# A change to a kernel

A Trainium2 kernel in raw Bass. Each change is traced through the code before it is run; then its result is given, and at the end why.

## The inputs

From the reference program:

~~~python
kernel_name = 'mk_seq_postln_d1_jaxref_r8_8682ca'
_drawn_inputs = setup_inputs
def setup_inputs(seed: int=0):
    np.random.seed(seed)
    _w = jnp.asarray
    def _L0_attn_setup():
        import jax, jax.numpy as jnp
        import numpy as np
        import math
        B, T, E = (1, 256, 128)
        H = 16
        D = E // H
        L = 64
        key = jax.random.key(seed)
        ks = jax.random.split(key, 7)
        s = lambda fan: 1.0 / math.sqrt(fan)
        return {'hidden_states': jax.random.normal(ks[0], (B, T, E), dtype=jnp.float32), 'Wq': jax.random.normal(ks[1], (E, E), dtype=jnp.float32) * s(E), 'Wk_down': jax.random.normal(ks[2], (L, E), dtype=jnp.float32) * s(E), 'Wv_down': jax.random.normal(ks[3], (L, E), dtype=jnp.float32) * s(E), 'q_to_latent': jax.random.normal(ks[4], (H, D, L), dtype=jnp.float32) * s(D), 'v_up': jax.random.normal(ks[5], (H, L, D), dtype=jnp.float32) * s(L), 'Wout': jax.random.normal(ks[6], (E, E), dtype=jnp.float32) * s(E)}
    _L0_attn_in = _L0_attn_setup()
    def _L0_ffn_setup():
        import jax, jax.numpy as jnp
        import numpy as np
        B, S, D = (4, 256, 128)
        E, H, TOP_K = (8, 256, 2)
        key = jax.random.key(seed)
        k_x, k_g, k_w1, k_w2, k_w3 = jax.random.split(key, 5)
        s_d = 1.0 / np.sqrt(D)
        s_h = 1.0 / np.sqrt(H)
        return {'x': jax.random.normal(k_x, (B, S, D), dtype=jnp.float32), 'w_gate': jax.random.normal(k_g, (D, E), dtype=jnp.float32) * s_d, 'w1': jax.random.normal(k_w1, (E, D, H), dtype=jnp.float32) * s_d, 'w3': jax.random.normal(k_w3, (E, D, H), dtype=jnp.float32) * s_d, 'w2': jax.random.normal(k_w2, (E, H, D), dtype=jnp.float32) * s_h}
    _L0_ffn_in = _L0_ffn_setup()
    _d = {'L0_attn_hidden_states': _L0_attn_in['hidden_states'], 'L0_attn_Wq': _L0_attn_in['Wq'], 'L0_attn_Wk_down': _L0_attn_in['Wk_down'], 'L0_attn_Wv_down': _L0_attn_in['Wv_down'], 'L0_attn_q_to_latent': _L0_attn_in['q_to_latent'], 'L0_attn_v_up': _L0_attn_in['v_up'], 'L0_attn_Wout': _L0_attn_in['Wout'], 'L0_ffn_w_gate': _L0_ffn_in['w_gate'], 'L0_ffn_w1': _L0_ffn_in['w1'], 'L0_ffn_w3': _L0_ffn_in['w3'], 'L0_ffn_w2': _L0_ffn_in['w2']}
    _x0 = _d['L0_attn_hidden_states']
    _d['L0_attn_hidden_states'] = jax.random.normal(jax.random.fold_in(jax.random.key(seed), 1), (16, 512, 128), dtype=_x0.dtype)
    del _x0
    return _d
def setup_inputs(seed=0):
    import zlib
    import numpy as np
    out = dict(_drawn_inputs(seed))
    spreads = {}
    factors = {}
    for name, (base, spread) in spreads.items():
        noise = np.random.default_rng([zlib.crc32(name.encode()), seed]).standard_normal(out[name].shape)
        drawn = base * np.exp(spread * noise) if base else spread * noise
        out[name] = jnp.asarray(drawn.astype(out[name].dtype))
    for name, factor in factors.items():
        out[name] = (out[name] * factor).astype(out[name].dtype)
    return out
~~~

## The kernel

This version passes the check below. Parts that the changes do not touch are left out, as marked.

~~~python
import concourse.bass as bass
from concourse import mybir
from contextlib import ExitStack
FP32 = mybir.dt.float32
BF16 = mybir.dt.bfloat16
INT32 = mybir.dt.int32
UINT32 = mybir.dt.uint32
ALU = mybir.AluOpType
ACT = mybir.ActivationFunctionType
AX = mybir.AxisListType
P = 128
NEG = -1e30
EPS = 1e-5
PARTS = 3
Q_ROWS = [(0, 0, 3), (3, 1, 2), (5, 2, 1)]
K_ROWS = [(0, 0, 3), (3, 0, 2), (5, 0, 1)]
SLOTS = 6
MAX_ROW = 96
STACK = 3
class Batch:
    def __init__(self, turns, off, count):
        self.turns, self.off, self.count = turns, off, count
        self.num = turns * STACK + off
        self.buf = off % STACK
        self.round = turns + off // STACK
    def plus(self, k):
        return Batch(self.turns, self.off + k, self.count)
    @property
    def exists(self):
        return not isinstance(self.num, int) or 0 <= self.num < self.count
def wait(eng, sem, value):
    if not isinstance(value, int) or value > 0:
        eng.wait_ge(sem, value)
def wait_apart(eng, sem, value, passed):
    if not isinstance(value, int):
        eng.wait_ge(sem, value)
        eng.sem_inc(passed, 1)
    elif value > 0:
        eng.wait_ge(sem, value)
def over_batches(eng, count, step):
    full_from, full_to = 3, count - 2
    turns = (full_to - full_from) // STACK
    for b in range(-2, full_from):
        step(Batch(0, b, count))
    if turns:
        with eng.Fori(0, turns) as i:
            for u in range(STACK):
                step(Batch(i, full_from + u, count))
    for b in range(full_from + turns * STACK, count + 2):
        step(Batch(0, b, count))
def build(nc, hidden, Wq, Wk_down, Wv_down, q_to_latent, v_up, Wout, w_gate, w1, w3, w2, out):
    B, T, E = hidden.shape
    H, D, L = q_to_latent.shape
    TT = T // P
    QUAD = 4
    QUADS = H // QUAD
    HP = QUAD // 2
    EB = 10
    MB = EB // 2
    CT = 32
    SC = float(L) ** -0.5
    X = w_gate.shape[1]
    TOP = 2
    F = w1.shape[2]
    FC = F // P
    TOKENS = B * T
    REGION = TOKENS + P
    ROW = E + 2
    SPARE = X * REGION
    JOBS = -(-(TOP * TOKENS + X * (P - 1)) // P)
    JOBS += JOBS % 2
    NOWHERE = float(4 * TOKENS)
    xs_dram = nc.dram_tensor("expert_rows", (SPARE + P, ROW), FP32, kind="Internal").ap()
    y_dram = nc.dram_tensor("expert_results", (TOP * TOKENS, E), FP32, kind="Internal").ap()
    x1_dram = nc.dram_tensor("x1", (TOKENS, E), FP32, kind="Internal").ap()
    keep = ExitStack()
    base = keep.enter_context(nc.sbuf_tensor("next_row", [P, X], FP32))
    ident = keep.enter_context(nc.sbuf_tensor("ident", [P, P], FP32))
    eps_col = keep.enter_context(nc.sbuf_tensor("eps_col", [P, 1], FP32))
    region0 = keep.enter_context(nc.sbuf_tensor("region0", [P, X], FP32))
    job_x = keep.enter_context(nc.sbuf_tensor("job_x", [1, JOBS], INT32))
    job_row = keep.enter_context(nc.sbuf_tensor("job_row", [1, JOBS], INT32))
    probs = keep.enter_context(nc.sbuf_tensor("probs", [P, 2, EB, T], FP32))
# ... lines 84 to 86 left out
    with ctx:
        def sb(name, shape, dt=FP32):
            return ctx.enter_context(nc.sbuf_tensor(name, shape, dt))
        def ps(name, shape, dt=FP32):
            return ctx.enter_context(nc.psum_tensor(name, shape, dt))
        def sem(name):
            return ctx.enter_context(nc.semaphore(name))
        def sems(name, n):
            return [sem(f"{name}{i}") for i in range(n)]
        def dram(name, shape, dt=FP32):
            return nc.dram_tensor(name, shape, dt, kind="Internal").ap()
# ... lines 98 to 112 left out
        woutT = sb("woutT", [P, E])
        x_in = sb("x_in", [P, STACK, TT, E])
        x_res = sb("x_res", [P, STACK, TT, E])
        xT = sb("xT", [P, T])
        qk_parts = [sb("q_parts", [P, PARTS, T], BF16), sb("k_parts", [P, PARTS, T], BF16)]
        qk_rest = [sb("q_rest", [P, T]), sb("k_rest", [P, T])]
        q_stack = [sb(f"q_stack{i}", [P, H, T], BF16) for i in range(STACK)]
        k_stack = [sb(f"k_stack{i}", [P, H, T], BF16) for i in range(STACK)]
        v_aug = sb("v_aug", [P, STACK, TT * H * 2 * D + CT - 2 * D])
        part_max = sb("part_max", [P, QUADS * HP, 5, 4])
        row_max = sb("row_max", [P, H, TT])
# ... lines 124 to 138 left out
        before = sb("before", [P, P], BF16)
# ... lines 140 to 170 left out
        padding = sb("padding", [P, ROW])
        values_flat = v_aug[0:1].rearrange("p s n -> p (s n)")
        probs_flat = probs[0:1, 1].rearrange("p k t -> p (k t)")
        past_end, inside, first = [a.rearrange("p (j x) -> p j x", x=X) for a in (
# ... lines 175 to 181 left out
        s_const = sem("constants_made")
        s_wt = sem("weight_product_done")
        s_wc = sem("weight_copied")
        s_zero = sems("stacks_cleared", STACK)
        s_vones = sem("v_ones_made")
        s_xin = sems("x_in_loaded", STACK)
        s_xres = sems("x_res_loaded", STACK)
        s_xt = sem("x_transposed")
        s_xtc = sem("xT_copied")
        s_proj = sem("q_or_k_projected")
# ... lines 192 to 234 left out
        s_rr = sem("ranks_read")
        s_ro = sem("row_step")
        s_im = sem("image_doubled")
        s_rows = sem("rows_made")
        s_sct = sem("rows_scattered")
        s_pl = sem("plan_step")
        s_padi = sem("padding_rows_known")
        s_pad = sem("padding_stored")
        s_ew = sem("expert_weights_loaded")
        WEIGHTS = 8 * 16
        def exps(b, g, k):
            return (b.num * QUADS + g) * EB + k + 1
        def maxes(b, g, k):
            return (b.num * QUADS + g) * MB + k + 1
        TRI = 6
        def quad(b, g):
            return b.num * QUADS + g
        NX = STACK
        x_dram = hidden.rearrange("b (i p) e -> b p i e", p=P)
        x1_v = x1_dram.rearrange("(b i p) e -> b p i e", p=P, i=TT)
        def clear_stacks(eng, i):
            for n, stack in enumerate((q_stack[i], k_stack[i])):
                eng.memset(stack[:].rearrange("p h t -> p (h t)").bitcast(FP32), 0.0).then_inc(s_zero[i], 1)
            eng.wait_ge(s_zero[i], 2)
            eng.memset(k_stack[i][MAX_ROW:P], 1.0).then_inc(s_zero[i], 1)
            eng.wait_ge(s_zero[i], 3)
        block = ctx.enter_context(nc.Block())
        @block.sync
        def _(sp):
            sp.dma_start(wq_nat[:], Wq).then_inc(s_w, 16)
            sp.dma_start(wout_nat[:], Wout).then_inc(s_w, 16)
            sp.dma_start(qtl_nat[:], q_to_latent.rearrange("h d l -> (h d) l")).then_inc(s_w, 16)
            sp.dma_start(wkd[:], Wk_down).then_inc(s_w, 16)
            sp.dma_start(wg[:], w_gate).then_inc(s_w, 16)
            sp.dma_start(wvd[:], Wv_down).then_inc(s_w, 16)
            sp.dma_start(vup[:, 0:H // 2], v_up[0:H // 2].rearrange("h l d -> l h d")).then_inc(s_w, 16)
            sp.dma_start(vup[:, H // 2:H], v_up[H // 2:H].rearrange("h l d -> l h d")).then_inc(s_w, 16)
            def store_parts(b, w):
                sp.wait_ge(s_parts, 2 * b.num + w + 1)
                for p in range(PARTS):
                    sp.dma_start(parts_dram[w][b.buf][p].rearrange("d h t -> h d t"), qk_parts[w][:, p, :])\
                      .then_inc(s_pst[w][b.buf], 16)
            def load_stack(b, w):
                parts, rows, stack = parts_dram[w][b.buf], (Q_ROWS, K_ROWS)[w], (q_stack, k_stack)[w][b.buf]
                sp.wait_ge(s_pst[w][b.buf], PARTS * 16 * (b.round + 1))
                sp.wait_ge(s_zero[b.buf], 3)
                wait(sp, s_sc, exps(b.plus(-STACK), QUADS - 1, EB - 1))
                for first, part, n in rows:
                    dst = stack[first * D:(first + n) * D].rearrange("p h t -> p (h t)")
                    if w == 0:
                        src = parts[part:part + 1].rearrange("o d h t -> o d (h t)").broadcast_to([n, D, H * T])
                    else:
                        src = parts[part:part + n].rearrange("o d h t -> (o d) (h t)")
                    sp.dma_start(dst, src).then_inc(s_stk[b.buf], 16)
            def step(b):
                done, prev, nxt, far = b.plus(-2), b.plus(-1), b.plus(1), b.plus(2)
                if far.exists:
                    wait(sp, s_xt, far.num - STACK + 1)
                    sp.dma_start(x_in[:, far.buf], x_dram[far.num]).then_inc(s_xin[far.buf], 16)
                if prev.exists:
                    sp.dma_start(x_res[:, prev.buf], x_dram[prev.num]).then_inc(s_xres[prev.buf], 16)
                if done.exists:
                    sp.wait_ge(s_x1, done.num + 1)
                    sp.dma_start(x1_v[done.num], image[:, :, 0, 0:E]).then_inc(s_out, 16)
                if far.exists:
                    store_parts(far, 0)
                if prev.exists:
                    sp.wait_ge(s_oc, quad(prev, QUADS - 1) + 1)
                    dst = heads_dram[prev.buf].rearrange("(g q) r t -> q r g t", q=QUAD)
                    for q in range(QUAD):
                        sp.dma_start(dst[q], heads_out[CT * q:CT * q + D + 1]).then_inc(s_hd[prev.buf], 16)
                if far.exists:
                    load_stack(far, 0)
                if prev.exists:
                    sp.wait_ge(s_hd[prev.buf], QUAD * 16 * (prev.round + 1))
                    wait(sp, s_ht, prev.num)
                    sp.dma_start(denom[:], heads_dram[prev.buf][:, D, :].rearrange("h (c t) -> h c t", c=D))\
                      .then_inc(s_nd[prev.buf], 16)
                    sp.dma_start(numer[:], heads_dram[prev.buf][:, 0:D, :]).then_inc(s_nd[prev.buf], 16)
                if far.exists:
                    store_parts(far, 1)
                    load_stack(far, 1)
                if prev.exists:
                    sp.wait_ge(s_rd, prev.num + 1)
                    sp.dma_start(recip_dram[prev.buf].rearrange("h (c t) -> h c t", c=D), rden[:])\
                      .then_inc(s_rst[prev.buf], 16)
                    sp.wait_ge(s_rst[prev.buf], 16 * (prev.round + 1))
                    sp.dma_start(rden_all[:],
                                 recip_dram[prev.buf].rearrange("h (o t) -> h o t", o=1).broadcast_to([H, D, T]))\
                      .then_inc(s_rl[prev.buf], 16)
                if nxt.exists:
                    sp.wait_ge(s_nmp, nxt.num + 1)
                    for p in range(PARTS):
                        sp.dma_start(q_stack[nxt.buf][MAX_ROW + p:MAX_ROW + p + 1].rearrange("o h (i t) -> o (h i) t", i=TT),
                                     max_parts[:, p, :]).then_inc(s_nmd[nxt.buf], 16)
            over_batches(sp, B, step)
            sp.wait_ge(s_pv, QUADS * B)
# ... lines 332 to 344 left out
        def _(pool):
# ... lines 346 to 349 left out
                               pattern=[[-1, P]], channel_multiplier=1).then_inc(s_const, 1)
            pool.affine_select(out=ahead[:], in_=ahead[:], compare_op=ALU.is_ge, fill=NEG, base=0,
                               pattern=[[0, 2], [-1, P]], channel_multiplier=1).then_inc(s_const, 1)
            pool.wait_ge(s_const, 4)
            pool.tensor_copy(ident_bf[:], ident[:]).then_inc(s_const, 1)
            pool.memset(eps_col[:], EPS).then_inc(s_const, 1)
            pool.memset(ones_bf[:], 1.0).then_inc(s_const, 1)
            pool.memset(tmp_f[:], 1.0).then_inc(s_const, 1)
            pool.iota(iota_i[:], pattern=[[1, X]], base=0, channel_multiplier=0).then_inc(s_const, 1)
            pool.iota(dest_i[:], pattern=[[P, TT], [TOKENS, TOP]], base=0, channel_multiplier=1).then_inc(s_const, 1)
            pool.wait_ge(s_const, 10)
            pool.affine_select(out=tmp_f[:], in_=tmp_f[:], compare_op=ALU.is_gt, fill=0.0, base=0,
                               pattern=[[1, P]], channel_multiplier=-1).then_inc(s_const, 1)
            pool.wait_ge(s_const, 11)
            pool.tensor_copy(before[:], tmp_f[:]).then_inc(s_const, 1)
            pool.iota(iota_ji[:], pattern=[[1, JOBS]], base=0, channel_multiplier=0).then_inc(s_const, 1)
            pool.memset(ones_x[:], 1.0).then_inc(s_const, 1)
            pool.memset(padding[:], 0.0).then_inc(s_const, 1)
            pool.wait_ge(s_const, 15)
            pool.memset(padding[:, E + 1:E + 2], NOWHERE).then_inc(s_const, 1)
            for i in range(STACK):
                pool.memset(v_aug[:, i], 1.0).then_inc(s_vones, 1)
            for i in range(1, STACK):
                clear_stacks(pool, i)
            def step(b):
                prev, far, done = b.plus(-1), b.plus(2), b.plus(-2)
                def clear_future(g, pr):
                    k, pt = 5 * pr, probs[:, g % 2]
                    full = pt[:, k:k + 2, 0:P]
                    wait_apart(pool, s_exp, exps(b, g, k + 1), s_passed_pool)
                    pool.affine_select(out=full, in_=full, compare_op=ALU.is_ge, fill=0.0, base=0,
                                       pattern=[[0, 2], [1, P]], channel_multiplier=-1).then_inc(s_tri, 1)
                    odd = pt[:, k + 2:k + 4, 0:2 * P].rearrange("p e (i t) -> p e i t", i=2)
                    wait_apart(pool, s_exp, exps(b, g, k + 3), s_passed_pool)
                    pool.affine_select(out=odd, in_=odd, compare_op=ALU.is_ge, fill=0.0, base=0,
                                       pattern=[[0, 2], [0, 2], [1, P]], channel_multiplier=-1).then_inc(s_tri, 1)
                    both = pt[:, k + 4, :].rearrange("p (e t) -> p e t", e=2)[:, :, 0:P]
                    wait_apart(pool, s_exp, exps(b, g, k + 4), s_passed_pool)
                    pool.affine_select(out=both, in_=both, compare_op=ALU.is_ge, fill=0.0, base=0,
                                       pattern=[[0, 2], [1, P]], channel_multiplier=-1).then_inc(s_tri, 1)
                def last_part(w):
                    wait_apart(pool, s_mid, 2 * far.num + w + 1, s_passed_pool)
                    pool.tensor_tensor(qk_parts[w][:, 2, :], qk_rest[w][:], qk_parts[w][:, 1, :], ALU.subtract)\
                        .then_inc(s_parts, 1)
                def scatter(tiles):
                    wait_apart(pool, s_rows, done.num + 1, s_passed_pool)
                    wait_apart(pool, s_im, done.num + 1, s_passed_pool)
                    for i in tiles:
                        for j in range(TOP):
                            pool.indirect_dma_start(
                                out=xs_dram, out_offset=bass.IndirectOffsetOnAxis(ap=row_i[:, i, j:j + 1], axis=0),
                                in_=image[:, i, j, :], in_offset=None).then_inc(s_sct, 16)
                for g in range(QUADS):
                    for pr in range(HP):
                        if b.exists:
                            clear_future(g, pr)
                        if (g, pr) in ((0, 1), (1, 0)) and far.exists:
                            last_part(g)
                        if (g, pr) == (1, 1) and done.exists:
                            wait_apart(pool, s_x1, done.num + 1, s_passed_pool)
                            pool.tensor_copy(image[:, :, 1, 0:E], image[:, :, 0, 0:E]).then_inc(s_im, 1)
                        if (g, pr) == (2, 1) and prev.exists:
                            wait_apart(pool, s_rl[prev.buf], 16 * (prev.round + 1), s_passed_pool)
                            wait_apart(pool, s_nd[prev.buf], 2 * 16 * (prev.round + 1), s_passed_pool)
                            wait_apart(pool, s_op, prev.num, s_passed_pool)
                            pool.tensor_tensor(headsT[:], numer[:], rden_all[:], ALU.mult).then_inc(s_ht, 1)
                        if g == 3 and done.exists:
                            scatter(range(TT // HP * pr, TT // HP * (pr + 1)))
            over_batches(pool, B, step)
            pool.wait_ge(s_sct, TT * TOP * 16 * B)
        @block.tensor
        def _(pe):
            pe.wait_ge(s_w, WEIGHTS)
            pe.wait_ge(s_const, 3)
            pe.transpose(misc[:, 0:P], wq_nat[:], ident[:]).then_inc(s_wt, 1)
            pe.transpose(misc[:, P:2 * P], wout_nat[:], ident[:]).then_inc(s_wt, 1)
            pe.transpose(misc[0:L, 2 * P:3 * P], qtl_nat[:], ident[:]).then_inc(s_wt, 1)
            pe.wait_ge(s_wc, 3)
            pe.matmul(misc[:, 0:P], wkd[:], qtlT[:], start=True, stop=True).then_inc(s_wt, 1)
            pe.matmul(misc[:, P:2 * P], wvd[:], vup[:].rearrange("l h d -> l (h d)"), start=True, stop=True)\
              .then_inc(s_wt, 1)
            pe.wait_ge(s_wc, 5)
            pe.wait_ge(s_wc, 5)
            def score_unit(b, g, k):
                n = exps(b, g, k)
                if k == 0 and g == 0:
                    pe.wait_ge(s_nmd[b.buf], PARTS * 16 * (b.round + 1))
                wait(pe, s_exp, n - 2)
                bank, kk, pr = score[:, k % 2], k % 5, k // 5
                ks, qs = k_stack[b.buf], q_stack[b.buf]
                R = MAX_ROW + PARTS
                def mm(c0, j, h, start):
                    return pe.matmul(bank[:, c0:c0 + T - P * j], ks[0:R, h, P * j:P * j + P], qs[0:R, h, P * j:T],
                                     start=start, stop=True, skip_group_check=True)
                h0 = QUAD * g + 2 * pr
                if kk < 2:
                    last = mm(0, 0, h0 + kk, True)
                elif kk < 4:
                    mm(0, 3, h0 + kk - 2, True)
                    last = mm(P, 1, h0 + kk - 2, False)
                else:
                    mm(0, 2, h0, True)
                    last = mm(2 * P, 2, h0 + 1, False)
                last.then_inc(s_sc, 1)
            def max_bank(b, g, k):
# ... lines 455 to 459 left out
                bank, kk, pr = maxs[:, (g * MB + k // 2) % 2, k % 2], k % 5, k // 5
                ks, qs = k_stack[b.buf], q_stack[b.buf]
                def mm(c0, i, h, start):
                    pe.matmul(bank[:, c0:c0 + P * (i + 1)], qs[0:MAX_ROW, h, P * i:P * i + P],
                              ks[0:MAX_ROW, h, 0:P * (i + 1)], start=start, stop=False, skip_group_check=True)
                def mask(cols, n):
                    return pe.matmul(cols, ident_bf[:], ahead[:, 0:n], start=False, stop=True, skip_group_check=True)
# ... lines 467 to 480 left out
            def attend(b, g, j):
# ... lines 482 to 487 left out
                for q in range(QUAD):
# ... lines 489 to 496 left out
                    else:
                        src = pt[:, 5 * pr + 2 + e, 0:P]
                    last = pe.matmul(attn[CT * q:CT * (q + 1), P * j:T], v_aug[:, b.buf, v0:v0 + CT], src,
                                     start=j == 0, stop=j == TT - 1)
                if j == TT - 1:
                    last.then_inc(s_pv, 1)
            def small(b, g, k):
                prev, nxt, far = b.plus(-1), b.plus(1), b.plus(2)
                done = b.plus(-2)
                if (g, k) == (0, 0) and far.exists:
                    pe.wait_ge(s_xin[far.buf], 16 * (far.round + 1))
                    wait(pe, s_vc, far.num)
                    wait(pe, s_nmr, b.num + 1)
                    wait(pe, s_rr, done.num)
                    wait(pe, s_res, done.num + 1)
                    for i in range(TT):
                        last = pe.transpose(misc[:, P * i:P * i + P], x_in[:, far.buf, i, :], ident[:])
                    last.then_inc(s_xt, 1)
                if (g, k) in ((0, 3), (0, 7)) and far.exists:
                    w = int(k == 7)
                    if w == 0:
                        pe.wait_ge(s_xtc, far.num + 1)
# ... lines 519 to 533 left out
                    last.then_inc(s_x1t, 1)
                if (g, k) == (1, 9) and done.exists:
                    pe.wait_ge(s_x1tc, done.num + 1)
                    for i in range(TT):
                        last = pe.matmul(misc[:, X * i:X * i + X], x1T[:, P * i:P * i + P], wg[:], start=True, stop=True)
                    last.then_inc(s_lg, 1)
                if (g, k) == (2, 7) and done.exists:
                    pe.wait_ge(s_oh, done.num + 1)
                    n = 0
                    for j in range(TOP):
                        ch = chosen_bf[:, :, j, :]
                        pe.matmul(misc[:, 0:TT * X].rearrange("p (i x) -> p i x", i=TT), before[:], ch, start=j == 0, stop=False,
                                  skip_group_check=True)
                        for s in range(1, TT):
                            pe.matmul(misc[:, s * X:TT * X].rearrange("p (i x) -> p i x", x=X), ones_bf[:], ch[:, 0:TT - s],
                                      start=False, stop=False, skip_group_check=True)
                        for i in range(TT):
                            last = pe.matmul(misc[:, TT * X:TT * X + X], ones_bf[:], ch[:, i], start=False, stop=True,
                                             skip_group_check=True)
                    last.then_inc(s_rk, 1)
                if (g, k) == (3, 2) and nxt.exists:
                    pe.wait_ge(s_rm, nxt.num + 1)
                    if far.exists:
                        pe.wait_ge(s_vc, far.num + 1)
                    wait(pe, s_rr, done.num + 1)
                    wait_apart(pe, s_res, prev.num, s_passed_pe)
                    pe.transpose(misc[0:H * TT, 0:P], row_max[:].rearrange("p h i -> p (h i)"), ident[:]).then_inc(s_nmt, 1)
                if (g, k) == (3, 6) and prev.exists:
                    if nxt.exists:
                        pe.wait_ge(s_nmr, nxt.num + 1)
                    wait(pe, s_rr, done.num + 1)
                    wait(pe, s_res, prev.num)
                    pe.wait_ge(s_ht, prev.num + 1)
                    for i in range(TT):
                        last = pe.matmul(misc[:, P * i:P * i + P], headsT[:, P * i:P * i + P], woutT[:], start=True, stop=True)
                    last.then_inc(s_op, 1)
            def step(b):
                for g in range(QUADS):
                    mb, mg = (b.plus(1), g + 1) if g + 1 < QUADS else (b.plus(2), 0)
                    pb, pg = (b, g - 1) if g else (b.plus(-1), QUADS - 1)
                    for k in range(EB):
                        if b.exists:
                            score_unit(b, g, k)
                        small(b, g, k)
                        if mb.exists:
                            max_bank(mb, mg, k)
                        if pb.exists and k % 2 and k > 1:
                            attend(pb, pg, k // 2 - 1)
            over_batches(pe, B, step)
        @block.scalar
        def _(act):
            act.preload_act_table_set("natural_log_exp_and_others")
            def step(b):
                prev, nxt, far, done = b.plus(-1), b.plus(1), b.plus(2), b.plus(-2)
                for g in range(QUADS):
                    ob, og = (b, g - 2) if g >= 2 else (b.plus(-1), g + QUADS - 2)
                    for k in range(EB):
                        if b.exists:
                            if k == 0:
                                wait(act, s_pv, quad(b, g) - 1)
                            act.wait_ge(s_sc, exps(b, g, k))
                            act.activation(probs[:, g % 2, k, :], score[:, k % 2], ACT.Exp).then_inc(s_exp, 1)
                        if (g, k) == (0, 1) and far.exists:
                            act.wait_ge(s_xt, far.num + 1)
                            wait(act, s_v, far.num)
                            act.activation(xT[:], misc[:], ACT.Copy).then_inc(s_xtc, 1)
                        if (g, k) in ((0, 7), (1, 1)) and far.exists:
                            w = g
                            act.wait_ge(s_rest, 2 * far.num + w + 1)
                            act.activation(qk_parts[w][:, 1, :], qk_rest[w][:], ACT.Copy).then_inc(s_mid, 1)
                        if (g, k) in ((0, 4), (0, 8)) and far.exists:
                            w = int(k == 8)
                            act.wait_ge(s_proj, 2 * far.num + w + 1)
                            before = far.plus(-1)
                            wait(act, s_pst[w][before.buf], PARTS * 16 * (before.round + 1))
                            act.activation(qk_parts[w][:, 0, :], misc[:], ACT.Copy).then_inc(s_hi, 1)
                        if ob.exists and k == 1 and og % 2 == 0:
                            act.wait_ge(s_pv, quad(ob, og) + 1)
                            if og == 0:
                                before = ob.plus(-1)
                                wait(act, s_hd[before.buf], QUAD * 16 * (before.round + 1))
                            act.activation(heads_out[:, og], attn[:], ACT.Copy).then_inc(s_oc, 1)
                        if (g, k) == (3, 3) and nxt.exists:
                            act.wait_ge(s_nmt, nxt.num + 1)
                            wait(act, s_nmd[b.buf], PARTS * 16 * (b.round + 1))
                            act.activation(max_parts[:, 0, :], misc[0:H * TT, 0:P], ACT.Copy, scale=-1.0).then_inc(s_nm0, 1)
                        if (g, k) == (1, 6) and done.exists:
                            act.wait_ge(s_x1t, done.num + 1)
                            act.activation(x1T[:], misc[:], ACT.Copy).then_inc(s_x1tc, 1)
                        if (g, k) == (2, 6) and done.exists:
                            act.wait_ge(s_gap, done.num + 1)
                            act.activation(odds[:], gap[:], ACT.Exp).then_inc(s_odds, 1)
                        if (g, k) == (0, 2) and done.exists:
                            act.wait_ge(s_st, 2 * (done.num + 1))
                            act.activation(log_var[:], mean_var[:, :, 1], ACT.Ln, bias=eps_col[:]).then_inc(s_ln, 1)
                            act.wait_ge(s_ln, done.num + 1)
                            act.activation(rstd[:], log_var[:], ACT.Exp, scale=-0.5).then_inc(s_rs, 1)
            act.wait_ge(s_const, 6)
            over_batches(act, B, step)
        @block.vector
        def _(dve):
            clear_stacks(dve, 0)
            for n, (dst, src, scale) in enumerate([
                (wqT[:], misc[:, 0:P], SC), (woutT[:], misc[:, P:2 * P], 1.0), (qtlT[:], misc[0:L, 2 * P:3 * P], 1.0),
                (wkT[:], misc[:, 0:P], 1.0), (wvT[:], misc[:, P:2 * P], 1.0),
            ]):
                dve.wait_ge(s_wt, 3 if n < 3 else 5)
                dve.tensor_scalar_mul(dst, src, scale).then_inc(s_wc, 1)
            dve.wait_ge(s_const, 12)
            dve.tensor_copy(iota_x[:], iota_i[:]).then_inc(s_ch, 1)
            dve.tensor_copy(dest[:].rearrange("p i j -> p (i j)"), dest_i[:]).then_inc(s_ch, 1)
            dve.wait_ge(s_ch, 2)
            dve.tensor_scalar_mul(region0[:], iota_x[:], float(REGION)).then_inc(s_ch, 1)
            dve.tensor_scalar_mul(base[:], iota_x[:], float(REGION)).then_inc(s_ch, 1)
            CHOICE, PLACE = 4, 8
            def choose(b):
                n = 4 + CHOICE * b.num
                dve.wait_ge(s_lg, b.num + 1)
                dve.tensor_copy(logits[:].rearrange("p i x -> p (i x)"), misc[:, 0:TT * X]).then_inc(s_ch, 1)
                wait_apart(dve, s_ch, n + 1, s_passed_dve)
                for i in range(TT):
                    last = dve.max(top[:, i], logits[:, i])
                last.then_inc(s_ch, 1)
                dve.wait_ge(s_ch, n + 2)
                dve.tensor_tensor(gap[:], top[:, :, 1], top[:, :, 0], ALU.subtract).then_inc(s_gap, 1)
                for i in range(TT):
                    last = dve.max_index(top_at[:, i], top[:, i], logits[:, i])
                last.then_inc(s_ch, 1)
                dve.wait_ge(s_ch, n + 3)
                dve.tensor_copy(top_f[:], top_at[:, :, 0:TOP]).then_inc(s_ch, 1)
                dve.wait_ge(s_ch, n + 4)
                dve.tensor_tensor(chosen_bf[:].rearrange("p i j x -> p (i j) x"),
                                  iota_x[:].rearrange("p (o x) -> p o x", o=1).to_broadcast([P, TT * TOP, X]),
                                  top_f[:].rearrange("p i (j o) -> p (i j) o", o=1).to_broadcast([P, TT * TOP, X]),
                                  ALU.is_equal).then_inc(s_oh, 1)
# ... lines 669 to 692 left out
            def max_unit(b, g, m):
                dve.wait_ge(s_msc, maxes(b, g, m))
                flat = part_max[:].rearrange("p a k i -> p (a k i)")
                first = (g * MB + m) * 8
                if m == 0 and g == 0:
                    wait(dve, s_rm, b.num)
                dve.tensor_reduce(flat[:, first:first + 8],
                                  maxs[:, (g * MB + m) % 2].rearrange("p c (i t) -> p (c i) t", t=P), AX.X, ALU.max)\
                   .then_inc(s_mx, 1)
            def step(b):
                prev, nxt, far, done = b.plus(-1), b.plus(1), b.plus(2), b.plus(-2)
                for g in range(QUADS):
                    mb, mg = (b.plus(1), g + 1) if g + 1 < QUADS else (b.plus(2), 0)
                    ob, og = (b, g - 2) if g >= 2 else (b.plus(-1), g + QUADS - 2)
                    for m in range(MB):
                        if mb.exists:
                            max_unit(mb, mg, m)
                        if ob.exists and m == 0 and og % 2 == 1:
                            dve.wait_ge(s_pv, quad(ob, og) + 1)
                            dve.tensor_copy(heads_out[:, og], attn[:]).then_inc(s_oc, 1)
                        if (g, m) in ((0, 2), (0, 4)) and far.exists:
                            w = int(m == 4)
                            dve.wait_ge(s_hi, 2 * far.num + w + 1)
                            dve.tensor_tensor(qk_rest[w][:], misc[:], qk_parts[w][:, 0, :], ALU.subtract).then_inc(s_rest, 1)
                        if (g, m) == (1, 1) and far.exists:
                            dve.wait_ge(s_v, far.num + 1)
                            dve.wait_ge(s_vones, far.buf + 1)
                            wait(dve, s_pv, quad(far.plus(-STACK), QUADS - 1) + 1)
                            v_rows = v_aug[:, far.buf, 0:TT * H * 2 * D].rearrange("p (n d) -> p n d", d=2 * D)
                            dve.tensor_copy(v_rows[:, :, 0:D], misc[:].rearrange("p (n d) -> p n d", d=D))\
                               .then_inc(s_vc, 1)
                        if (g, m) == (2, 1) and done.exists:
                            choose(done)
                        if (g, m) == (2, 4) and done.exists:
                            place(done)
                        if (g, m) == (1, 4) and prev.exists:
                            dve.wait_ge(s_nd[prev.buf], 2 * 16 * (prev.round + 1))
                            dve.reciprocal(rden[:], denom[:]).then_inc(s_rd, 1)
                        if (g, m) == (3, 4) and prev.exists:
                            dve.wait_ge(s_op, prev.num + 1)
                            dve.wait_ge(s_xres[prev.buf], 16 * (prev.round + 1))
                            resid = x_res[:, prev.buf]
                            dve.tensor_tensor(resid.rearrange("p i e -> p (i e)"), misc[:],
                                              resid.rearrange("p i e -> p (i e)"), ALU.add).then_inc(s_res, 1)
                            dve.wait_ge(s_res, prev.num + 1)
                            for i in range(TT):
                                last = dve.bn_stats(stats[:, i], resid[:, i])
                            last.then_inc(s_st, 1)
                            wait_apart(dve, s_st, 2 * prev.num + 1, s_passed_dve)
                            for i in range(TT):
                                last = dve.bn_aggr(mean_var[:, i], stats[:, i])
                            last.then_inc(s_st, 1)
                        if (g, m) == (0, 3) and done.exists:
                            dve.wait_ge(s_rs, done.num + 1)
# ... lines 747 to 751 left out
                            last.then_inc(s_x1, 1)
                        if (g, m) == (3, 2) and nxt.exists:
                            dve.wait_ge(s_nm0, nxt.num + 1)
                            dve.scalar_tensor_tensor(out=max_rest[:], in0=misc[0:H * TT, 0:P], scalar=-1.0,
                                                     in1=max_parts[:, 0, :], op0=ALU.mult, op1=ALU.subtract).then_inc(s_nmr, 1)
                            dve.wait_ge(s_nmr, nxt.num + 1)
                            dve.tensor_copy(max_parts[:, 1, :], max_rest[:]).then_inc(s_nm1, 1)
                            dve.wait_ge(s_nm1, nxt.num + 1)
                            dve.tensor_tensor(max_parts[:, 2, :], max_rest[:], max_parts[:, 1, :], ALU.subtract)\
                               .then_inc(s_nmp, 1)
                    if g == 2 and nxt.exists:
                        pm = part_max[:]
                        dve.wait_ge(s_mx, maxes(nxt, QUADS - 1, MB - 1))
                        wait(dve, s_nmt, nxt.num)
                        rm = row_max[:].rearrange("p (a e) i -> p a e i", e=2)
                        dve.tensor_reduce(rm[:, :, :, 3], pm[:, :, 0:2, :], AX.X, ALU.max)
# ... lines 768 to 772 left out
            def link(ins):
                done[0] += 1
                ins.then_inc(s_pl, 1)
                dve.wait_ge(s_pl, done[0])
            def along(ap):
                return ap.rearrange("p (o x) -> p o x", o=1).to_broadcast([1, JOBS, X])
            def across(ap):
                return ap.rearrange("p (j o) -> p j o", o=1).to_broadcast([1, JOBS, X])
# ... lines 781 to 808 left out
def experts(nc, B, T, E, X, F, ROW, SPARE, JOBS, xs_dram, y_dram, x1_dram, out,
            job_x, job_row, w13, w2s, ident, eps_col):
    TT = T // P
    TOP = 2
    FC = F // P
    TOKENS = B * T
    XR = 8
    YR = 8
    TR = 4
    AHEAD = 2
    ctx = ExitStack()
    with ctx:
        def sb(name, shape, dt=FP32):
            return ctx.enter_context(nc.sbuf_tensor(name, shape, dt))
        def ps(name, shape, dt=FP32):
            return ctx.enter_context(nc.psum_tensor(name, shape, dt))
        def sem(name):
            return ctx.enter_context(nc.semaphore(name))
        def sems(name, n):
            return [sem(f"{name}{i}") for i in range(n)]
# ... lines 829 to 835 left out
        RB = 4
        NB = 8
# ... lines 838 to 852 left out
        s_x = sems("rows_loaded", XR)
        s_xt = sem("rows_transposed")
        s_xc = sem("rowsT_copied")
        s_h = sem("hidden_ready")
# ... lines 857 to 877 left out
        o_v = out.rearrange("b (i p) e -> b p i e", p=P)
        def over_jobs(eng, step, lead, lag):
            lo, hi = 2 * XR, JOBS - XR
            for n in range(-lead, lo):
                step(n, n % XR)
            with eng.Fori(0, (hi - lo) // XR) as i:
                for u in range(XR):
                    step(i * XR + lo + u, u)
            for n in range(lo + (hi - lo) // XR * XR, JOBS + lag):
                step(n, n % XR)
        def is_job(n):
            return not isinstance(n, int) or 0 <= n < JOBS
        block = ctx.enter_context(nc.Block())
        @block.sync
        def _(sp):
            def step(n, u):
                if is_job(n):
                    wait(sp, s_yc, n - XR + 1)
                    row = sp.value_load(job_row[0:1, bass.ds(n, 1)], min_val=0, max_val=SPARE)
                    sp.dma_start(rows[:, u, :], xs_dram[bass.ds(row, P), :]).then_inc(s_x[u], 16)
                if isinstance(n, int) and n < 2 * XR:
                    for b in range(n, B, 2 * XR):
                        sp.dma_start(xa[:, b], x_v[b]).then_inc(s_xa, 16)
            over_jobs(sp, step, 0, 0)
            for u in range(YR):
                sp.wait_ge(s_sc[u], 16 * len(range(u, JOBS, YR)))
            for b in range(B):
                wait(sp, s_a1, b - NB + 1)
                for j in range(TOP):
                    sp.dma_start(ya[:, b % NB, j], y_v[j, b]).then_inc(s_l[b % NB], 16)
            for b in range(B):
                sp.wait_ge(s_f, b + 1)
                sp.dma_start(o_v[b], fin[:, b % RB]).then_inc(s_o[b % RB], 16)
            for u in range(RB):
                sp.wait_ge(s_o[u], 16 * len(range(u, B, RB)))
        @block.gpsimd
        def _(pool):
            def step(n, u):
                if is_job(n):
                    wait_apart(pool, s_yc, n + 1, s_passed_pool)
                    wait_apart(pool, s_to, n + 1, s_passed_pool)
                    pool.indirect_dma_start(out=y_dram, out_offset=bass.IndirectOffsetOnAxis(ap=res_to[:, u:u + 1], axis=0),
                                            in_=res[:, u, :], in_offset=None, bounds_check=TOP * TOKENS - 1,
                                            oob_is_err=False).then_inc(s_sc[u], 16)
            over_jobs(pool, step, 0, 0)
            for b in range(B):
                pool.wait_ge(s_l[b % NB], TOP * 16 * (b // NB + 1))
                wait(pool, s_a2, b - RB + 1)
                pool.tensor_tensor(yy[:, b % RB], ya[:, b % NB, 0], ya[:, b % NB, 1], ALU.add).then_inc(s_a1, 1)
        @block.tensor
        def _(pe):
            loaded = {}
            def expert_of(n, u, k):
                if not isinstance(n, int) and u == 0 and k == 0:
                    loaded.clear()
                key = n + k if isinstance(n, int) else ("turn", u + k)
                if key not in loaded:
                    loaded[key] = pe.value_load(job_x[0:1, bass.ds(n + k, 1)], min_val=0, max_val=X - 1)
                return loaded[key]
            def step(n, u):
                v = u % 2
                ahead, back, back2 = n + AHEAD, n - 1, n - 2
                if is_job(ahead):
                    a = (u + AHEAD) % XR
                    pe.wait_ge(s_x[a], rounds(ahead, a))
                    wait(pe, s_xc, ahead - 1)
                    pe.transpose(psX[:, a % 2, 0:P], rows[:, a, 0:E], ident[:]).then_inc(s_xt, 1)
                if is_job(n):
                    x = expert_of(n, u, 0)
                    pe.wait_ge(s_xc, n + 1)
                    wait(pe, s_m, n - 1)
                    pe.matmul(psH[:, v, :], rowsT[:, u % TR, :], w13[:, bass.ds(x, 1), :].rearrange("p o f -> p (o f)"),
                              start=True, stop=True).then_inc(s_h, 1)
                if is_job(back2):
                    x2 = expert_of(n, u, -2)
                if is_job(n + 1) and (isinstance(n, int) or u + 1 < XR):
                    expert_of(n, u, 1)
                if is_job(back):
                    pe.wait_ge(s_m, back + 1)
                    wait(pe, s_hc, back - 1)
                    for c in range(FC):
                        last = pe.transpose(psT[:, 1 - v, P * c:P * c + P], hid[:, 1 - v, P * c:P * c + P], ident[:])
                    last.then_inc(s_ht, 1)
                if is_job(back2):
                    pe.wait_ge(s_hc, back2 + 1)
                    wait(pe, s_yc, back2 - 1)
                    for c in range(FC):
                        last = pe.matmul(psY[:, v, 0:E], hidT[:, v, c, :], w2s[:, bass.ds(x2, 1), c, :].rearrange("p o e -> p (o e)"),
                                         start=c == 0, stop=c == FC - 1)
                    last.then_inc(s_y, 1)
            def rounds(n, u):
                if isinstance(n, int):
                    return 16 * (n // XR + 1)
                return (n - (u % XR)) * (16 // XR) + 16
            over_jobs(pe, step, AHEAD, 2)
        @block.scalar
        def _(act):
            act.preload_act_table(ACT.Silu)
            def step(n, u):
                v = u % 2
                ahead, back2 = n + AHEAD, n - 2
                if is_job(ahead):
                    a = (u + AHEAD) % XR
                    act.wait_ge(s_xt, ahead + 1)
                    wait(act, s_h, ahead - TR + 1)
                    act.activation(rowsT[:, a % TR, :], psX[:, a % 2, 0:P], ACT.Copy).then_inc(s_xc, 1)
                if is_job(n):
                    act.wait_ge(s_h, n + 1)
                    wait(act, s_m, n - 1)
                    act.activation(gate[:, v, :], psH[:, v, 0:F], ACT.Silu).then_inc(s_g, 1)
                if is_job(back2):
                    w = (u - 2) % YR
                    act.wait_ge(s_y, back2 + 1)
                    if not isinstance(back2, int) or back2 >= YR:
                        act.wait_ge(s_sc[w], rounds(back2, w) - 16)
                    act.activation(res[:, w, :], psY[:, v, 0:E], ACT.Copy, scale=rows[:, w, E:E + 1]).then_inc(s_yc, 1)
            def rounds(n, u):
                if isinstance(n, int):
                    return 16 * (n // YR + 1)
                return (n - (u % YR)) * (16 // YR) + 16
            over_jobs(act, step, AHEAD, 2)
            act.preload_act_table_set("natural_log_exp_and_others")
            def scale(b):
                act.wait_ge(s_mv, b + 1)
                act.activation(log_var[:, b % RB], mean_var[:, b % RB, :, 1], ACT.Ln, bias=eps_col[:]).then_inc(s_lg, 1)
                act.wait_ge(s_lg, b + 1)
                act.activation(rstd[:, b % RB], log_var[:, b % RB], ACT.Exp, scale=-0.5).then_inc(s_rs, 1)
            def normalize(b):
                act.wait_ge(s_sh, b + 1)
                if b >= RB:
                    act.wait_ge(s_o[b % RB], 16 * (b // RB))
                for i in range(TT):
                    last = act.activation(fin[:, b % RB, i], tot[:, b % RB, i], ACT.Identity, bias=shift[:, b % RB, i:i + 1],
                                          scale=rstd[:, b % RB, i:i + 1])
                last.then_inc(s_f, 1)
            for b in range(B):
                scale(b)
                if b:
                    normalize(b - 1)
            normalize(B - 1)
        @block.vector
        def _(dve):
            def step(n, u):
                v = u % 2
                back = n - 1
                if is_job(n):
                    w = u % YR
                    if not isinstance(n, int) or n >= YR:
                        dve.wait_ge(s_sc[w], rounds(n, w) - 16)
                    dve.wait_ge(s_h, n + 1)
                    dve.tensor_copy(res_to[:, w:w + 1], rows[:, u, E + 1:E + 2]).then_inc(s_to, 1)
                    dve.wait_ge(s_g, n + 1)
                    wait(dve, s_ht, n - 1)
                    dve.tensor_tensor(hid[:, v, :], gate[:, v, :], psH[:, v, F:2 * F], ALU.mult).then_inc(s_m, 1)
                if is_job(back):
                    dve.wait_ge(s_ht, back + 1)
                    wait(dve, s_y, back - 1)
                    dve.tensor_copy(hidT[:, 1 - v].rearrange("p c t -> p (c t)"), psT[:, 1 - v, 0:F]).then_inc(s_hc, 1)
            def rounds(n, u):
                if isinstance(n, int):
                    return 16 * (n // YR + 1)
                return (n - (u % YR)) * (16 // YR) + 16
            over_jobs(dve, step, 0, 1)
            def total(b):
                dve.wait_ge(s_a1, b + 1)
                wait(dve, s_f, b - RB + 1)
                dve.tensor_tensor(tot[:, b % RB], xa[:, b], yy[:, b % RB], ALU.add).then_inc(s_a2, 1)
                dve.wait_ge(s_a2, b + 1)
                for i in range(TT):
                    last = dve.bn_stats(stats[:, i], tot[:, b % RB, i])
                last.then_inc(s_st, 1)
                dve.wait_ge(s_st, b + 1)
                for i in range(TT):
                    last = dve.bn_aggr(mean_var[:, b % RB, i], stats[:, i])
                last.then_inc(s_mv, 1)
            def shift_of(b):
                dve.wait_ge(s_rs, b + 1)
                dve.scalar_tensor_tensor(out=shift[:, b % RB], in0=mean_var[:, b % RB, :, 0], scalar=-1.0, in1=rstd[:, b % RB],
                                         op0=ALU.mult, op1=ALU.mult).then_inc(s_sh, 1)
            dve.wait_ge(s_xa, 16 * B)
            for b in range(B):
                total(b)
                if b:
                    shift_of(b - 1)
            shift_of(B - 1)
_INS = ["L0_attn_hidden_states", "L0_attn_Wq", "L0_attn_Wk_down", "L0_attn_Wv_down", "L0_attn_q_to_latent",
        "L0_attn_v_up", "L0_attn_Wout", "L0_ffn_w_gate", "L0_ffn_w1", "L0_ffn_w3", "L0_ffn_w2"]
def kernel(**inputs):
# ... lines 1066 to 1070 left out
    for name in _INS:
        a = _np.ascontiguousarray(inputs[name])
        arrays[f"in_{name}_dram"] = a
        args.append(nc.dram_tensor(f"in_{name}_dram", a.shape, mybir.dt.from_np(a.dtype), kind="ExternalInput").ap())
    shape = inputs[_INS[0]].shape
    out = nc.dram_tensor("out_dram", shape, FP32, kind="ExternalOutput").ap()
# ... lines 1077 to 1080 left out
~~~

## The check

Each version is built for the chip and then run in the instruction-level simulator with its race detector on. The run must end, and the outputs must be finite and agree with the reference within bounds. A version can fail by a data race, a semaphore race, a deadlock, NaN or inf, wrong values, a read of memory that it has not written, or a refusal by the build. The simulator fills memory that was never written with NaN and refuses most reads of bytes that still belong to an earlier tile. The race detector takes semaphore waits and drains, with what follows from them, as order. Queue order serves between TensorE's matmuls and transposes, except in the row-tile case below; on another engine it does not order a compute instruction's write after an earlier compute instruction's read, whatever the distance. It also counts as data races, when nothing orders them, two engines on one PSUM bank and 32-partition quadrant, reads included; two matmuls from different row tiles of one tiling mode into one bank and quadrant; and two Pool instructions in which different Q7 cores both read or both write the same 16 partitions, the cores being counted from each operand's start partition. A wait on an engine's compute instruction covers its earlier compute instructions. Most reads of SBUF or PSUM bytes last written under another tensor's name are refused, padding included.

## Change 1, to the kernel above

~~~diff
--- before.py
+++ after.py
@@ -38,7 +38,7 @@
     elif value > 0:
         eng.wait_ge(sem, value)
 def over_batches(eng, count, step):
-    full_from, full_to = 3, count - 2
+    full_from, full_to = 3, count - 3
     turns = (full_to - full_from) // STACK
     for b in range(-2, full_from):
         step(Batch(0, b, count))
@@ -252,15 +252,15 @@
         NX = STACK
         x_dram = hidden.rearrange("b (i p) e -> b p i e", p=P)
         x1_v = x1_dram.rearrange("(b i p) e -> b p i e", p=P, i=TT)
+        BF16_ONES = 1.0 + 0x3F80 / 2 ** 23
         def clear_stacks(eng, i):
-            for n, stack in enumerate((q_stack[i], k_stack[i])):
-                eng.memset(stack[:].rearrange("p h t -> p (h t)").bitcast(FP32), 0.0).then_inc(s_zero[i], 1)
-            eng.wait_ge(s_zero[i], 2)
-            eng.memset(k_stack[i][MAX_ROW:P], 1.0).then_inc(s_zero[i], 1)
-            eng.wait_ge(s_zero[i], 3)
+            for stack in (q_stack[i], k_stack[i]):
+                eng.memset(stack[0:MAX_ROW].rearrange("p h t -> p (h t)").bitcast(FP32), 0.0).then_inc(s_zero[i], 1)
+            eng.memset(k_stack[i][MAX_ROW:P].rearrange("p h t -> p (h t)").bitcast(FP32), BF16_ONES).then_inc(s_zero[i], 1)
         block = ctx.enter_context(nc.Block())
         @block.sync
         def _(sp):
+            sp.dma_start(x_in[:, 0], x_dram[0]).then_inc(s_xin[0], 16)
             sp.dma_start(wq_nat[:], Wq).then_inc(s_w, 16)
             sp.dma_start(wout_nat[:], Wout).then_inc(s_w, 16)
             sp.dma_start(qtl_nat[:], q_to_latent.rearrange("h d l -> (h d) l")).then_inc(s_w, 16)
@@ -288,9 +288,10 @@
                     sp.dma_start(dst, src).then_inc(s_stk[b.buf], 16)
             def step(b):
                 done, prev, nxt, far = b.plus(-2), b.plus(-1), b.plus(1), b.plus(2)
-                if far.exists:
-                    wait(sp, s_xt, far.num - STACK + 1)
-                    sp.dma_start(x_in[:, far.buf], x_dram[far.num]).then_inc(s_xin[far.buf], 16)
+                coming = b.plus(3)
+                if coming.exists:
+                    wait(sp, s_xt, coming.num - STACK + 1)
+                    sp.dma_start(x_in[:, coming.buf], x_dram[coming.num]).then_inc(s_xin[coming.buf], 16)
                 if prev.exists:
                     sp.dma_start(x_res[:, prev.buf], x_dram[prev.num]).then_inc(s_xres[prev.buf], 16)
                 if done.exists:
@@ -367,12 +368,11 @@
             pool.memset(padding[:], 0.0).then_inc(s_const, 1)
             pool.wait_ge(s_const, 15)
             pool.memset(padding[:, E + 1:E + 2], NOWHERE).then_inc(s_const, 1)
-            for i in range(STACK):
-                pool.memset(v_aug[:, i], 1.0).then_inc(s_vones, 1)
-            for i in range(1, STACK):
-                clear_stacks(pool, i)
+            clear_stacks(pool, 0)
             def step(b):
                 prev, far, done = b.plus(-1), b.plus(2), b.plus(-2)
+                if isinstance(b.num, int) and 0 < far.num < STACK:
+                    clear_stacks(pool, far.num)
                 def clear_future(g, pr):
                     k, pt = 5 * pr, probs[:, g % 2]
                     full = pt[:, k:k + 2, 0:P]
@@ -428,7 +428,6 @@
             pe.matmul(misc[:, 0:P], wkd[:], qtlT[:], start=True, stop=True).then_inc(s_wt, 1)
             pe.matmul(misc[:, P:2 * P], wvd[:], vup[:].rearrange("l h d -> l (h d)"), start=True, stop=True)\
               .then_inc(s_wt, 1)
-            pe.wait_ge(s_wc, 5)
             pe.wait_ge(s_wc, 5)
             def score_unit(b, g, k):
                 n = exps(b, g, k)
@@ -551,7 +550,7 @@
                             last = pe.matmul(misc[:, TT * X:TT * X + X], ones_bf[:], ch[:, i], start=False, stop=True,
                                              skip_group_check=True)
                     last.then_inc(s_rk, 1)
-                if (g, k) == (3, 2) and nxt.exists:
+                if (g, k) == (3, 3) and nxt.exists:
                     pe.wait_ge(s_rm, nxt.num + 1)
                     if far.exists:
                         pe.wait_ge(s_vc, far.num + 1)
@@ -632,7 +631,8 @@
             over_batches(act, B, step)
         @block.vector
         def _(dve):
-            clear_stacks(dve, 0)
+            for i in range(STACK):
+                dve.memset(v_aug[:, i], 1.0).then_inc(s_vones, 1)
             for n, (dst, src, scale) in enumerate([
                 (wqT[:], misc[:, 0:P], SC), (woutT[:], misc[:, P:2 * P], 1.0), (qtlT[:], misc[0:L, 2 * P:3 * P], 1.0),
                 (wkT[:], misc[:, 0:P], 1.0), (wvT[:], misc[:, P:2 * P], 1.0),
@@ -723,7 +723,7 @@
                                .then_inc(s_vc, 1)
                         if (g, m) == (2, 1) and done.exists:
                             choose(done)
-                        if (g, m) == (2, 4) and done.exists:
+                        if (g, m) == (3, 0) and done.exists:
                             place(done)
                         if (g, m) == (1, 4) and prev.exists:
                             dve.wait_ge(s_nd[prev.buf], 2 * 16 * (prev.round + 1))
~~~

### Trace

1. Hunks in order.
- `over_batches`: `full_to` goes from `count - 2` to `count - 3`; this sets the loop range on all five engines.
- `clear_stacks`: zero memsets shrink to `stack[0:MAX_ROW]`; the ones memset goes through an FP32 view with `BF16_ONES`; both `s_zero` waits are removed.
- Sync: a first load of `x_in[:, 0]` on `s_xin[0]`.
- Sync `step`: the `x_in` load moves from `far` (b+2) to `coming` (b+3); touches `s_xt` and `s_xin`.
- Pool: the `v_aug` memsets leave; Pool clears stack 0 up front and stacks 1 and 2 inside `step`.
- PE: a duplicate `wait_ge(s_wc, 5)` is dropped.
- PE: the `row_max` transpose moves from (3,2) to (3,3); touches `misc`, `s_nmt`, `s_rr`.
- DVE: takes the `v_aug` memsets (`s_vones`) and no longer clears stack 0.
- DVE: `place(done)` moves from (2,4) to (3,0).

2. Loop range, B = 16. Before: turns = (14−3)//3 = 3. After: (13−3)//3 = 3. `Fori` covers b = 3..11 in both versions, and the tail is 12..17. Inside the loop `exists` is always true, so `coming.num` must stay below 16; it runs 6..14. In the tail, b = 12 gives 15, and b = 13 gives 16, which does not exist. With `off` = 3+u, `coming.buf` = (6+u)%3 = u, which equals num%3. Indices stay in bounds.

3. `x_in` loads. Batch 0 is the new prologue load, b = −2 loads 1, b = −1 loads 2, and b = 12 loads 15. Each batch is loaded once.
- PE waits `s_xin[far.buf] >= 16*(far.round+1)`. Buffer 0 holds batches 0, 3, 6… and reaches 16, 32, 48…, matching the rounds.
- Overwrite: the load of batch n waits `s_xt >= n-2`, that is the transpose of batch n−3, the last reader of the slot. At b = 0, n = 3 waits `s_xt >= 1`, given by PE at step −2. At step b the wait is b+1, the transpose of batch b, made at PE step b−2, so no cycle forms.
- Can two loads share `s_xin[buf]` in flight? The Trainium skill, "DMA: Bandwidth & Descriptors", warns of this. Load n+3 issues only after the transpose of n, which followed PE's wait on load n's full count. One load per semaphore is in flight.

4. `BF16_ONES`. 1.0 is 0x3F800000 and 0x3F80 × 2⁻²³ adds 0x3F80 to the mantissa, giving 0x3F803F80: two bf16 ones, exact in fp32. The view is 16×512 bf16 = 4096 fp32 words per partition on partitions 96..127. The start partition 96 is the one the earlier memset used, and the destination is SBUF, legal for Pool.

5. Removed waits in `clear_stacks`. The wait at 2 ordered the ones after the zeros on `k_stack[96:128]`; the zeros now stop at 95, so the writes do not overlap. The wait at 3 held the clearing engine only. `load_stack` keeps `sp.wait_ge(s_zero[b.buf], 3)`, and three increments still arrive per buffer.

6. Is any uncleared row read? `q_stack[96:128]` is no longer zeroed. `score_unit` reads `qs[0:99]`; rows 96..98 are written for all (h, i, t) by the `max_parts` DMAs, and PE waits on `s_nmd` at (0,0). `max_bank` reads `[0:MAX_ROW]` only. Rows 99..127 are never read. `ks[96:99]` holds the ones, ordered through `s_zero` to Sync, then `s_nmd`. Rows 48..95 are zero in both stacks.

7. Pool against Pool, with cores counted from each operand's start partition. `clear_stacks(pool, i)` now issues three memsets with no wait between them:
- `q_stack[i][0:96]`: cores 0..5 write partitions 0..95.
- `k_stack[i][0:96]`: the same cores on the same partitions.
- `k_stack[i][96:128]`: counted from start 96, core 0 writes 96..111 and core 1 writes 112..127.

Among these three, no 16-partition group is written by two different cores: the first two agree, and the third touches only groups 6 and 7.

8. The neighbours of the third memset. Just before `clear_stacks(pool, 0)` stands `pool.memset(padding[:, E + 1:E + 2], NOWHERE).then_inc(s_const, 1)`, over all 128 partitions from 0, so core 6 writes partitions 96..111 and core 7 writes 112..127. Pool's last wait is `wait_ge(s_const, 15)`, and that memset is increment 16. No Pool wait stands between it and the third memset, in which core 0 writes partitions 96..111. Two cores thus write the same 16 partitions, unordered. The removed `wait_ge(s_zero[i], 2)` was the line that closed this: a wait on the second memset covered all earlier Pool instructions. The rule as stated is by partitions, not by bytes, and the Trainium skill, "GPSIMD Engine Reference", says consecutive Pool instructions are no barrier between cores. The pair counts as a data race, in the prologue, on every schedule.

9. After the third memset. At step −2 Pool runs `last_part(0)`, writing 128 partitions of `qk_parts`, with core 6 on 96..111. Its wait is on `s_mid`: ACT, from `s_rest`, `s_hi`, `s_proj`, `s_xtc`, `s_xin[0]`. The load on `s_xin[0]` is issued first, and PE's waits on `s_const` at 3 precede the clears. Nothing printed in that chain passes `s_zero`, and the removed `wait_ge(s_zero[i], 3)` had ordered such pairs on Pool for stacks 1 and 2. A second unordered pair follows. At step −1, `clear_stacks(pool, 1)` follows `last_part(1)` of batch 0, again with no Pool wait on `s_parts`: a third. Step 0 repeats it for stack 2.

10. Late clears and deadlock. Stack 1 is cleared at the start of Pool step −1, after `last_part(1)` of batch 0, which needs only PE, ACT and DVE work of step −2. `load_stack(1, 0)` at Sync step −1 waits for it. PE's `max_bank(far, 0)` comes at g = 3. No cycle appears in the printed lines.

11. `v_aug` on DVE. The copy into `v_rows` keeps `dve.wait_ge(s_vones, far.buf + 1)`, which orders it after the memset of that slot.

12. Transpose at (3,3) and `place` at (3,0). `place` is left out, so its waits are not traced. PE waits `s_rr >= done.num+1` at (3,3); DVE at (3,0) first runs `max_unit(m=0)`, which needs PE's `max_bank` at k ≤ 1, issued before (3,3). DVE's m = 1 needs k = 3, issued after the transpose, which of DVE's work at g = 3 needs only `place`. ACT at (3,3) waits `s_nmt` after its exp for k = 3; PE issues the transpose straight after that score unit, and score k = 4 needs only exp k = 2. The `misc` readers are covered by the unchanged waits. Pool's scatter still waits on `s_rows`.

13. Weighing. Loads, values, coverage and the moved steps close on printed lines. The fault left is the memset starting at partition 96, which has lost the waits on both sides and stands unordered beside full-height Pool writes. It is met in the prologue, before any result exists. The forecast is a data race between Q7 cores; the doubt is whether the detector also demands overlapping bytes.

Verdict before the run: it fails with a data race (chance of passing: 30 in 100).

### Result

The version failed with a data race.

~~~text
RaceCondition: Serialization hazard (Pool instruction with Q7 core 6 writing SBUF partitions 96-111 then Pool instruction with Q7 core 0 writing SBUF partitions 96-111): the earlier instruction is Pool instruction #21 and engine Pool is only synchronized with Pool instructions through #20 when the current instruction issues; two Q7 cores both reading, or both writing, the same 16 SBUF partitions at the same time can corrupt data and hang the Pool engine (seen on trn2 hardware). Make the Pool engine wait for the earlier instruction's completion before it issues the current one.
Earlier instruction:
I-737 :  PL Memset wait:S[constants_made]>=15 out=[dt.float32@padding_set+129:[[130, 128], [1, 1]]] mode=Const constant=1191182336  update:S[constants_made]++1
Current instruction:
I-740 :  PL Memset out=[dt.float32@k_stack0_set+393216:[[4096, 32], [1, 4096]]] mode=Const constant=1065369472  update:S[stacks_cleared0]++1
~~~

## Trying a fix

Step 8 found this pair: I-737 is the `padding` memset, increment 16 of `s_const`, with core 6 on partitions 96-111; I-740 is the `k_stack0` ones memset, with core 0 there. Steps 8 and 9 need a wait on each side of it, which `clear_stacks` supplies for all three stacks.

~~~diff
--- before.py
+++ after.py
@@ -257,5 +257,7 @@
             for stack in (q_stack[i], k_stack[i]):
                 eng.memset(stack[0:MAX_ROW].rearrange("p h t -> p (h t)").bitcast(FP32), 0.0).then_inc(s_zero[i], 1)
+            eng.wait_ge(s_zero[i], 2)
             eng.memset(k_stack[i][MAX_ROW:P].rearrange("p h t -> p (h t)").bitcast(FP32), BF16_ONES).then_inc(s_zero[i], 1)
+            eng.wait_ge(s_zero[i], 3)
         block = ctx.enter_context(nc.Block())
         @block.sync
~~~

The wait for 2 covers every earlier Pool instruction, `padding` and `last_part` included; the wait for 3 holds later full-height ones until the ones memset ends. Both counts come from Pool's own earlier memsets, so neither wait can deadlock, and Sync still finds three increments per stack. The narrower clears, the FP32 view and the late clearing stay. What remains is a hidden second fault, likeliest around the moved `place`, whose lines are left out. Chance of passing: 87 in 100.

The patched version passed the check.

The passing run confirms that waits on both sides of the ones memset close the reported pair; it does not show whether the wait for 3 alone was needed. The patch cures the fault, with real ordering on Pool, though it was not run on a chip. It gives up the removal of the two waits, and so the chance for Pool to run ahead of a clear. The shorter clears, the FP32 view and the late clearing stay. No other printed place needs mending.

## Why change 1 failed

The rule comes from the check: two Pool instructions in which different Q7 cores both read or both write the same 16 partitions need a wait or an explicit drain on Pool between them, with cores counted from each operand's start partition.

Before the change, `clear_stacks(dve, 0)` kept stack 0 off Pool. For stacks 1 and 2, the waits on `s_zero` stood on both sides of the ones memset. The message reports corruption and hangs seen on trn2.

The trace in hindsight. The forecast of a data race was right. Step 8 decided it, with the exact pair of cores and instructions. One sentence of step 8 is inexact: the removed wait at 2 did not close this very pair, since the original cleared stack 0 on the Vector engine; it closed such pairs on Pool for stacks 1 and 2. The message settles the doubt of step 13: overlapping bytes are not required, since `padding` and `k_stack0` are different tensors. The further pairs of step 9 were not reported and were not run alone; the patched version orders them by the waits at 2 and 3. Steps 6, 9, 10 and 12 rested partly on left-out lines; the patched version keeps the hunks that steps 6, 10 and 12 examined, and passed. It takes back the removal of the waits that step 9 examined.

To carry over. When an instruction is moved to Pool, or a wait between Pool instructions is removed, and one operand starts at a partition other than 0, compare its partitions with those of the Pool instructions before and after it, whatever tensor they use. A wait or an explicit drain on Pool must stand on each side where different cores, counted from each operand's start partition, both read or both write the same 16 partitions.
